# A change to a kernel

A Trainium2 kernel in raw Bass. Each change is traced through the code before it is run; then its result is given, and at the end why.

## The inputs

From the reference program:

~~~python
kernel_name = 'mk_seq_postln_d2_jaxref_r8_551b4a'
~~~

The reference program's inputs, by name, type and shape:

~~~text
L0_attn_x: float32 [4, 1024, 128]
L0_attn_W_dq: float32 [64, 128]
L0_attn_W_uq: float32 [128, 64]
L0_attn_W_dkv: float32 [64, 128]
L0_attn_W_uk: float32 [128, 64]
L0_attn_W_uv: float32 [128, 64]
L0_attn_W_o: float32 [128, 128]
L0_ffn_Wqkv: float32 [6, 128, 3072]
L0_ffn_q_scale: float32 [6, 64]
L0_ffn_k_scale: float32 [6, 64]
L0_ffn_Wo: float32 [6, 1024, 128]
L0_ffn_ln_g: float32 [6, 128]
L0_ffn_ln_b: float32 [6, 128]
L0_ffn_W1: float32 [6, 128, 682]
L0_ffn_b1: float32 [6, 682]
L0_ffn_W2: float32 [6, 341, 128]
L0_ffn_b2: float32 [6, 128]
L1_attn_dw_w: float32 [128, 1, 4]
L1_attn_dw_b: float32 [128]
L1_attn_pw_w: float32 [128, 128]
L1_attn_pw_b: float32 [128]
L1_attn_conv_gamma: float32 [128]
L1_attn_gru_gamma: float32 [128]
L1_attn_ff_gamma: float32 [128]
L1_attn_w_hg: float32 [4, 32, 96]
L1_attn_w_out: float32 [4, 48, 32]
L1_attn_w_gate: float32 [128, 341]
L1_attn_w_value: float32 [128, 341]
L1_attn_w_ff_out: float32 [341, 128]
L1_ffn_wqkv: float32 [2, 128, 1536]
L1_ffn_q_scale: float32 [2, 64]
L1_ffn_k_scale: float32 [2, 64]
L1_ffn_wo: float32 [2, 512, 128]
L1_ffn_ln_g: float32 [2, 128]
L1_ffn_ln_b: float32 [2, 128]
L1_ffn_w1: float32 [2, 128, 682]
L1_ffn_b1: float32 [2, 682]
L1_ffn_w2: float32 [2, 341, 128]
L1_ffn_b2: float32 [2, 128]
~~~

## The kernel

This version passes the check below. Parts that the changes do not touch are left out, as marked.

~~~python
from contextlib import ExitStack
import numpy as np
import concourse.bass as bass
from concourse import mybir
F32 = mybir.dt.float32
BF16 = mybir.dt.bfloat16
ALU = mybir.AluOpType
ACT = mybir.ActivationFunctionType
AX_X = mybir.AxisListType.X
ds = bass.ds
P = 128
SEQS, SEQ = 4, 1024
TOK = SEQS * SEQ
TILES = SEQ // P
HALF = 512
X0 = P
PAD = 3 * P
HD = 64
GH = 8
GW = GH * HD
SCRATCH = 10 * 1024
ARENA = 27 * 1024
LEAD = 4
MASKED = -1e30
OFF = -3e38
HID = int(P * 4 * 2 / 3)
HC = [114, 114, 113]
HO = [0, 114, 228]
NORM_EPS = 1e-5
MLA_HEADS, MLA_HD, MLA_LAT = 16, 8, 64
DI = 48
CONV = 4
LOCAL = {"L0": dict(layers=6, groups=2, window=32), "L1": dict(layers=2, groups=1, window=64)}
AHEAD = 3
ROPE_TILES = TILES + AHEAD
def after(n):
    return n + 1 + LEAD
class Machine:
# ... lines 39 to 42 left out
        sb = self.sb
        self.xa = sb("xa", [P, X0 + TOK + PAD])
        self.xb = sb("xb", [P, X0 + TOK])
        self.xres = sb("xres", [P, X0 + TOK])
        self.hn = sb("hn", [P, TOK + HALF])
        self.ident = sb("ident", [P, P])
# ... lines 49 to 52 left out
        self.ident_bf = sb("ident_bf", [P, P], BF16)
        self.arena = sb("arena", [P, ARENA])
        self.psum = ctx.enter_context(nc.psum_tensor("psum", [P, 8, HALF], F32))
    def sb(self, name, shape, dt=F32):
        return self.ctx.enter_context(self.nc.sbuf_tensor(name, shape, dt))
# ... lines 58 to 65 left out
    def sem(self, name):
        s = self.ctx.enter_context(self.nc.semaphore(name))
        self.sems.append(s)
        return s
    def settle(self, eng):
        eng.sem_inc(self.settled, 1)
    def phase_end(self):
        nums = sorted(s.num for s in self.sems)
        self.nc.all_engine_barrier(sems_to_clear=range(nums[0], nums[-1] + 1))
# ... lines 75 to 77 left out
        self.sq, at = m.carve(0, [P, 2, HALF])
        self.lnv, at = m.carve(at, [P, 2, HALF])
        self.y0, at = m.carve(at, [P, 2, HALF])
        self.t1, at = m.carve(at, [P, 2, HALF])
        self.t2, at = m.carve(at, [P, 2, HALF])
        self.t3, at = m.carve(at, [P, 2, HALF])
        self.un, at = m.carve(at, [P, 2, HALF])
        self.fl, at = m.carve(at, [P, 2, HALF])
# ... lines 86 to 96 left out
    def phase(self, kind, terms=None, src=None, gain=None, bias=None, out=None, out_at=0, out2=None, sp_work=None):
        nc, m, s = self.m.nc, self.m, self
        layer = kind == "layer"
# ... lines 100 to 108 left out
        def chunk(buf, n, at=X0):
# ... lines 110 to 201 left out
                def _(pool):
                    for n in range(CH):
                        pool.wait_ge(s.s_out, after(n))
                        nc.gpsimd.tensor_copy(chunk(out2, n, out_at), chunk(out, n, out_at))
        m.phase_end()
class Ffn:
    def __init__(self, m):
        self.m = m
        self.w1 = m.sb("ffn_w1", [P, 2 * HID])
        self.w2 = m.sb("ffn_w2", [HC[0], 3, P])
        self.vec = m.sb("ffn_vec", [P, 9])
        self.gate, at = m.carve(0, [HC[0], 3, HALF])
        self.u, at = m.carve(at, [HC[0], 3, HALF])
# ... lines 215 to 221 left out
    def load(self, sp, w1, w2, vec):
        sp.dma_start(self.w1[:, :], w1).then_inc(self.s_load, 16)
        sp.dma_start(self.w2[:, 0:2, :], w2[0:HO[2], :].rearrange("(c p) n -> p c n", c=2)).then_inc(self.s_load, 16)
        sp.dma_start(self.w2[0:HC[2], 2, :], w2[HO[2]:HID, :]).then_inc(self.s_load, 16)
        sp.dma_start(self.vec[:, :], vec).then_inc(self.s_load, 16)
        sp.wait_ge(self.s_load, 64)
    def phase(self, src, dst, func, sp_work=None, pool_work=None):
# ... lines 229 to 232 left out
        with nc.Block() as block:
# ... lines 234 to 260 left out
            def _(act):
                act.preload_act_table(func)
                act.sem_inc(s.s_gate, LEAD)
                with act.Fori(0, CH) as n:
                    for c in range(3):
                        act.wait_ge(s.s_gp, after(3 * n + c))
                        act.wait_ge(s.s_u, after(3 * (n - 1) + c))
                        nc.scalar.activation(s.gate[0:HC[c], c, :], gates[0:HC[c], c, :], func,
                                             bias=s.vec[0:HC[c], 6 + c:7 + c]).then_inc(s.s_gate, 1)
            @block.vector
            def _(dve):
                dve.sem_inc(s.s_u, LEAD)
                dve.sem_inc(s.s_x, LEAD)
                with dve.Fori(0, CH) as n:
                    for c in range(3):
# ... lines 276 to 278 left out
                        nc.vector.scalar_tensor_tensor(s.u[0:HC[c], c, :], avals[0:HC[c], c, :], s.vec[0:HC[c], 3 + c:4 + c],
                                                       s.gate[0:HC[c], c, :], ALU.add, ALU.mult).then_inc(s.s_u, 1)
                    dve.wait_ge(s.s_down, after(n))
                    here = ds(X0 + n * HALF, HALF)
                    nc.vector.scalar_tensor_tensor(dst[:, here], down, s.vec[:, 2:3], src[:, here],
                                                   ALU.add, ALU.add).then_inc(s.s_x, 1)
        m.phase_end()
class Windowed:
    U = 4
    def __init__(self, m):
        self.m = m
        sb, sem, U = m.sb, m.sem, self.U
        self.wqkv, top = m.carve(SCRATCH, [P, 2 * 3 * GW])
        self.wo, top = m.carve(top, [P, 8, P])
# ... lines 293 to 298 stand in the diff
        self.h, at = m.carve(0, [P, U, P])
        self.sq, at = m.carve(at, [P, 2 * GW])
        self.ssq = sb("att_ssq", [P, 2 * GH])
        self.lnv = sb("att_lnv", [P, 2 * GH])
        self.y0 = sb("att_y0", [P, 2 * GH])
        self.t1 = sb("att_t1", [P, 2 * GH])
        self.t2 = sb("att_t2", [P, 2 * GH])
        self.t3 = sb("att_t3", [P, 2 * GH])
        self.rinv = sb("att_rinv", [P, 2 * GH])
        self.qkn, at = m.carve(at, [P, 2, GW])
        self.qcos, at = m.carve(at, [P, GW])
        self.qsin, at = m.carve(at, [P, GW])
        self.kcos, at = m.carve(at, [P, GW])
        self.ksin, at = m.carve(at, [P, GW])
        self.qr, at = m.carve(at, [P, GW])
        self.kr, at = m.carve(at, [P, GW])
        self.qt, at = m.carve(at, [P, 4, P])
        self.kt, top = m.carve(top, [P, U, 4, 2, P])
        self.v, top = m.carve(top, [P, U, GH, HD])
        self.vc, top = m.carve(top, [P, 2, GH, HD])
        self.mx = sb("att_mx", [P, GH])
        self.e, at = m.carve(at, [P, 2, GH, P])
        self.et, at = m.carve(at, [P, GH, P])
        self.den = sb("att_den", [P, GH])
        self.rden = sb("att_rden", [P, GH])
        self.ot, at = m.carve(at, [P, 4, P])
        assert at <= SCRATCH
        self.s_tile_staged = sem("att_tile_staged")
        self.s_q_k_projected = sem("att_q_k_projected")
        self.s_v_projected = sem("att_v_projected")
        self.s_squared = sem("att_squared")
        self.s_squares_summed = sem("att_squares_summed")
        self.s_sums_clamped = sem("att_sums_clamped")
        self.s_sums_ln = sem("att_sums_ln")
        self.s_norm_guess = sem("att_norm_guess")
        self.s_newton1 = sem("att_newton1")
        self.s_newton2 = sem("att_newton2")
# ... lines 336 to 345 left out
        self.s_q_copied = sem("att_q_copied")
        self.s_k_copied = sem("att_k_copied")
        self.s_v_copied = sem("att_v_copied")
        self.s_scores = sem("att_scores")
        self.s_maxima = sem("att_maxima")
        self.s_less_maxima = sem("att_less_maxima")
        self.s_exp = sem("att_exp")
        self.s_weights_transposed = sem("att_weights_transposed")
        self.s_weights_copied = sem("att_weights_copied")
        self.s_values_weighted = sem("att_values_weighted")
        self.s_weights_summed = sem("att_weights_summed")
        self.s_reciprocals = sem("att_reciprocals")
        self.s_weights_divided = sem("att_weights_divided")
        self.s_output_copied = sem("att_output_copied")
        self.s_output_projected = sem("att_output_projected")
        self.s_output_added = sem("att_output_added")
        self.s_loaded = sem("att_loaded")
        self.s_tables_loaded = sem("att_tables_loaded")
    def load(self, sp, wqkv, wo, scale_qk):
        for dst, src in [(self.wqkv[:, 0:wqkv.shape[-1]], wqkv), (self.wo[:, 0:wo.shape[1], :], wo), (self.scale_qk[:, :, :], scale_qk)]:
            sp.dma_start(dst, src).then_inc(self.s_loaded, 16)
        sp.wait_ge(self.s_loaded, 16 * 3)
    def scale_tables(self, pool, loading=False):
        H2 = HD // 2
        if loading:
            pool.wait_ge(self.s_loaded, 16 * 3)
        for i, (side, swap) in enumerate([(0, False), (0, True), (1, False), (1, True)]):
# ... lines 373 to 377 left out
    def phase(self, G, W, sp_work=None):
        nc, m, s, U = self.m.nc, self.m, self, self.U
        NT = U // G
        BODIES = TILES // NT
        UNITS = SEQS * BODIES * U
        ps = m.psum
        p_qk, p_v = ps[:, 0:2, :], ps[:, 2, :]
        p_qt, p_kt = ps[:, 3, :], ps[:, 4, :]
        p_s = ps[:, 3:5, :]
        p_et = ps[:, 6:8, :]
        p_ot, p_wo = ps[:, 5, :], ps[:, 5, 0:P]
        H2 = HD // 2
# ... lines 390 to 393 left out
        def flat(ap):
            return ap.rearrange("p h t -> p (h t)")
        def split(k):
            return k // G, k % G
        def tile_of(j, k):
            return ds(j * NT + split(k)[0], 1)
# ... lines 400 to 408 left out
        def pe_v(pe, n, k):
            tile, g = split(k)
            pe.wait_ge(s.s_v_copied, after(n - 1))
            at = (2 * G + g) * GW
            nc.tensor.matmul(p_v, s.h[:, tile % NT, :], s.wqkv[:, at:at + GW], start=True, stop=True, skip_group_check=True).then_inc(s.s_v_projected, 1)
# ... lines 414 to 438 left out
        def pe_transpose_weights(pe, n, k):
            pe.wait_ge(s.s_weights_divided, after(n))
            for b in range(2):
                pe.wait_ge(s.s_weights_copied, after(2 * (n - 1) + b))
                for c in range(4):
                    mm = nc.tensor.transpose(p_et[:, b, c * P:(c + 1) * P], s.e[:, k % 2, 4 * b + c, :], m.ident[:, :])
                mm.then_inc(s.s_weights_transposed, 1)
# ... lines 446 to 455 left out
        def pe_project_out(pe, n, k):
            pe.wait_ge(s.s_output_copied, after(n))
            for c in range(4):
                mm = nc.tensor.matmul(p_wo, s.wo[:, 4 * split(k)[1] + c, :], s.ot[:, c, :], start=c == 0, stop=True, skip_group_check=True)
            mm.then_inc(s.s_output_projected, 1)
# ... lines 461 to 470 left out
        def act_squares(act, n):
            act.wait_ge(s.s_q_k_projected, after(n))
            act.wait_ge(s.s_squares_summed, after(n - 1))
            nc.scalar.activation(s.sq[:, :].rearrange("p (a c) -> p a c", a=2), p_qk, ACT.Square).then_inc(s.s_squared, 1)
        def act_guess(act, n):
            act.wait_ge(s.s_sums_clamped, after(n))
            nc.scalar.activation(s.lnv[:, :], s.ssq[:, :], ACT.Ln, scale=2.0 ** 16).then_inc(s.s_sums_ln, 1)
            act.wait_ge(s.s_sums_ln, after(n))
            act.wait_ge(s.s_norm_inverse, after(n - 1))
            nc.scalar.activation(s.y0[:, :], s.lnv[:, :], ACT.Exp, scale=-0.5, bias=8 * float(np.log(2.0))).then_inc(s.s_norm_guess, 1)
        def act_qk(act, n, k):
            act.wait_ge(s.s_q_k_transposed, after(n))
            act.wait_ge(s.s_scores, after(n - 1))
            nc.scalar.activation(flat(s.qt[:, :, :]), p_qt, ACT.Copy).then_inc(s.s_q_copied, 1)
            src = p_kt.rearrange("p (c t) -> p c t", c=4)
            nc.scalar.activation(s.kt[0:HD, k % U, :, 0, :], src[0:HD], ACT.Copy)
            nc.scalar.activation(s.kt[HD:P, k % U, :, 1, :], src[HD:P], ACT.Copy).then_inc(s.s_k_copied, 1)
        def act_v(act, n, k):
            act.wait_ge(s.s_v_projected, after(n))
            act.wait_ge(s.s_values_weighted, after(n - 2))
            act.wait_ge(s.s_v_copied, after(n - 1))
            nc.scalar.activation(s.vc[P - W:P, k % 2, :, :], s.v[P - W:P, (k - G) % U, :, :], ACT.Copy)
            nc.scalar.activation(s.vc[0:P - W, k % 2, :, :], heads(p_v)[0:P - W], ACT.Copy)
            nc.scalar.activation(s.v[:, k % U, :, :], heads(p_v), ACT.Copy).then_inc(s.s_v_copied, 1)
        def act_exp(act, n, k):
            act.wait_ge(s.s_less_maxima, after(n))
            nc.scalar.activation(s.e[:, k % 2, :, :], s.e[:, k % 2, :, :], ACT.Exp).then_inc(s.s_exp, 1)
        def act_weights(act, n):
            act.wait_ge(s.s_values_weighted, after(n - 1))
            for b in range(2):
                act.wait_ge(s.s_weights_transposed, after(2 * n + b))
                nc.scalar.activation(flat(s.et[:, 4 * b:4 * b + 4, :]), p_et[:, b, :], ACT.Copy).then_inc(s.s_weights_copied, 1)
        def act_out(act, n):
            act.wait_ge(s.s_values_weighted, after(n))
            act.wait_ge(s.s_output_projected, after(n - 1))
            nc.scalar.activation(flat(s.ot[:, :, :]), p_ot, ACT.Copy).then_inc(s.s_output_copied, 1)
        def dve_sums(dve, n):
            dve.wait_ge(s.s_squared, after(n))
            dve.wait_ge(s.s_newton1, after(n - 1))
            nc.vector.reduce_sum(s.ssq[:, :], heads(s.sq[:, :]), AX_X).then_inc(s.s_squares_summed, 1)
# ... lines 511 to 578 left out
        def pool_divide(pool, n, k):
            pool.wait_ge(s.s_reciprocals, after(n))
            nc.gpsimd.tensor_tensor(s.e[:, k % 2, :, :], s.e[:, k % 2, :, :], s.rden[:, :].unsqueeze(2).to_broadcast([P, GH, P]),
                                    ALU.mult).then_inc(s.s_weights_divided, 1)
        with nc.Block() as block:
# ... lines 584 to 642 left out
            def _(dve):
# ... lines 644 to 656 left out
                with dve.Fori(0, SEQS) as seq:
                    with dve.Fori(0, BODIES) as j:
                        for k in range(U):
                            bi = seq * BODIES + j
# ... lines 661 to 669 left out
            def _(pool):
                for x in (s.s_sums_clamped, s.s_newton1, s.s_newton2, s.s_newton3, s.s_norm_inverse, s.s_k_cos, s.s_k_sin, s.s_k_rotated, s.s_weights_divided):
                    pool.sem_inc(x, LEAD)
                pool.sem_inc(s.s_output_copied, LEAD - 1)
                nc.gpsimd.memset(s.ot[:, :, :], 0.0).then_inc(s.s_output_copied, 1)
# ... lines 675 to 680 left out
                pool_divide(pool, 0, 0)
                with pool.Fori(0, SEQS) as seq:
                    with pool.Fori(0, BODIES) as j:
                        for k in range(U):
                            n = (seq * BODIES + j) * U + k
                            pool_rotate(pool, n + 2, j, k + 2)
# ... lines 687 to 692 stand in the diff
    TERMS = 6 * MLA_HD
    HB = 4
    UNITS = SEQS * MLA_HEADS // HB
    VW = MLA_HD + 1
    RING = (0, 1, 7)
    WEIGH = 6
    QUADS = [(0, b) for b in range(4)] + [(1, b) for b in range(8)]
    PIECES = [(3, 0), (2, 0), (1, 0), (0, 0), (7, 0), (7, 1), (6, 0), (5, 0), (4, 0), (6, 1), (5, 1), (4, 1)]
    def __init__(self, m):
        self.m = m
        sem = m.sem
        self.qs, at = self.wide(0)
        self.ks, at = self.wide(at)
        self.e, at = m.carve(at, [P, 8, HALF])
        self.oc, at = m.carve(at, [P, 2, HALF])
        self.y, at = m.carve(at, [P, TILES, P])
        self.mx0, at = m.carve(at, [P, 16])
        self.mxp, at = m.carve(at, [P, 2, 16])
        self.mx1, at = m.carve(at, [P, 16])
        self.rden, at = m.carve(at, [P, 4, self.HB])
        stage, at = self.bf(at, 2 * HALF)
        self.stage = stage.rearrange("p (s t) -> p s t", s=2)
        self.w = {}
        top = 0
        for name, rows in (("dq", 64), ("uqT", 64), ("dkv", 64), ("uk", P), ("uv", P), ("oT", P), ("aT", P), ("a", P),
                           ("keT", 64), ("kw", P), ("ve", 64), ("vw", P)):
            ap, top = m.carve(top, [P, P])
            self.w[name] = ap[0:rows]
        self.part, top = self.bf(top, 2 * 3 * HALF)
        self.rest, top = m.carve(top, [P, 2, HALF])
        self.rest2, top = m.carve(top, [P, 2, HALF])
        self.xt, top = m.carve(top, [P, SEQ])
# ... lines 725 to 727 left out
        self.s_weights_copied = sem("mla_weights_copied")
# ... lines 729 to 745 left out
        self.s_scores = sem("mla_scores")
        self.s_exp = sem("mla_exp")
        self.s_values_weighted = sem("mla_values_weighted")
        self.s_weighed_copied = sem("mla_weighed_copied")
        self.s_reciprocals = sem("mla_reciprocals")
# ... lines 751 to 753 left out
        ap, at = self.bf(at, MLA_HEADS // 2 * SEQ)
# ... lines 755 to 761 left out
            def _(sp):
                for name in ("dq", "uqT", "dkv", "uk", "uv", "oT"):
                    sp.dma_start(w[name][:, 0:widths.get(name, P)], t["mla_" + name]).then_inc(s.s_weights_loaded, 16)
# ... lines 765 to 773 left out
            def _(dve):
                for i, (name, a, _) in enumerate(steps):
                    dve.wait_ge(s.s_weights_multiplied, i + 1)
                    nc.vector.tensor_copy(w[name], m.psum[0:widths.get(a, P), 0, 0:P]).then_inc(s.s_weights_copied, 1)
# ... lines 778 to 780 left out
        scale = float(MLA_HD) ** -0.5
# ... lines 782 to 853 left out
    def attention(self, scratch):
        nc, m, s = self.m.nc, self.m, self
        HB, U, K, SPAN = self.HB, self.UNITS, len(self.QUADS), TILES // 2
        ps, row = m.psum, self.TERMS
# ... lines 858 to 860 left out
            def _(dve):
                nc.vector.memset(s.ks[32:64, :, :], 1.0)
                nc.vector.memset(ps[:, self.WEIGH, :], 0.0)
            @block.gpsimd
            def _(pool):
                nc.gpsimd.memset(s.ks[96:P, :, :], 1.0)
# ... lines 867 to 1124 left out
class Gru:
# ... lines 1126 to 1128 left out
        sb, sem = m.sb, m.sem
        self.taps, top = m.carve(SCRATCH, [P, CONV, P])
# ... lines 1131 to 1160 left out
            def _(sp):
                for dst, name in ((s.pwt, "gru_pwT"), (s.cols[:, 0:9], "gru_cols"), (s.w_hg, "gru_hg"), (s.w_out, "gru_out")):
                    sp.dma_start(dst, t[name]).then_inc(s.s_loaded, 16)
# ... lines 1164 to 1173 left out
            def _(pe):
                pe.wait_ge(s.s_loaded, 64)
                nc.tensor.matmul(m.psum[:, 0, 0:1], s.pwt[:, :], s.cols[:, 4:5], start=True, stop=True).then_inc(s.s_bias_product, 1)
# ... lines 1177 to 1205 left out
    def recurrence(self):
        nc, m, s, R = self.m.nc, self.m, self, self.ROWS
        hid, gate, down = m.psum[0:R, 0:2, :], m.psum[0:R, 2:4, :], m.psum[:, 4:6, :]
        with nc.Block() as block:
# ... lines 1210 to 1245 left out
            def _(dve):
                for x in (s.s_hidden_floor, s.s_hidden_value, s.s_values, s.s_states, s.s_added):
                    dve.sem_inc(x, LEAD)
                def add(n, half):
                    dve.wait_ge(s.s_states_projected, after(n))
                    here = ds(X0 + n * HALF, HALF)
                    nc.vector.tensor_tensor(m.xa[:, here], down[:, half, :], m.xb[:, here], ALU.add).then_inc(s.s_added, 1)
                with dve.Fori(0, SEQS) as seq:
                    for half in range(2):
# ... lines 1255 to 1259 left out
                        nc.vector.scalar_tensor_tensor(s.v[:, :, :], hid, 0.0, s.g[:, :, :], ALU.max, ALU.add).then_inc(s.s_hidden_value, 1)
                        dve.wait_ge(s.s_hidden_value, after(n))
                        dve.wait_ge(s.s_sigmoid_gate, after(n))
                        nc.vector.tensor_tensor(s.g[:, :, :], s.v[:, :, :], s.sg[:, :, :], ALU.mult).then_inc(s.s_values, 1)
# ... lines 1264 to 1267 left out
                        for c in range(2):
                            ins = nc.vector.tensor_tensor_scan(s.h[:, half, c, :], s.a[:, c, :], s.g[:, c, :],
                                                               0.0 if half == 0 else s.h[:, 0, c, HALF - 1:HALF], ALU.mult, ALU.add)
                        ins.then_inc(s.s_states, 1)
                        add(n, half)
        m.phase_end()
def shape_constants():
# ... lines 1275 to 1279 left out
    out = {"squares": np.concatenate(parts, 1).astype(f)}
    i = np.arange(P)
    for name, c in LOCAL.items():
        W = c["window"]
        lag = i[:, None] - i[None, :]
        own = np.where((lag >= 0) & (lag <= W), 0, MASKED)
# ... lines 1286 to 1291 stand in the diff
        t = np.arange(SEQ, dtype=f)
        freqs = t[:, None] * inv_freq[None, :]
        base = ((half + f(0.4 * HD)) / f(1.4 * HD)).astype(f)
        power = ((t - f(SEQ // 2)) / f(W // 2)).astype(f)
        scale = (base[None, :] ** power[:, None]).astype(f)
        cos, sin = np.cos(freqs).astype(f), np.sin(freqs).astype(f)
        tabs = []
# ... lines 1299 to 1302 left out
    keep = np.ones((P, ROPE_TILES), f)
# ... lines 1304 to 1310 left out
def ffn_vectors(gain, bias, b2, b1):
    import numpy as np
    L = gain.shape[0]
# ... lines 1314 to 1319 left out
def local_layout(d, pre, up):
    import numpy as np
    qk = np.stack([d[f"{pre}_ffn_q_scale"], d[f"{pre}_ffn_k_scale"]], 1)
    names = ("Wqkv", "Wo", "W1", "b1", "W2", "b2") if up else ("wqkv", "wo", "w1", "b1", "w2", "b2")
    wqkv, wo, w1, b1, w2, b2 = (d[f"{pre}_ffn_{n}"] for n in names)
# ... lines 1325 to 1331 left out
def gru_layout(d):
# ... lines 1333 to 1337 left out
    wo = np.zeros((2 * DI, 2, P), np.float32)
    for h in range(heads):
        pair, col = h // 2, (h % 2) * DI
        hg[h * hd:(h + 1) * hd, pair, col:col + DI] = g["w_hg"][h, :, 0:DI]
        hg[h * hd:(h + 1) * hd, 2 + pair, col:col + DI] = g["w_hg"][h, :, DI:]
        wo[col:col + DI, pair, h * hd:(h + 1) * hd] = g["w_out"][h]
    return {"gru_pwT": g["pw_w"].T, "gru_cols": cols, "gru_hg": hg, "gru_out": wo,
            "gru_w1": np.concatenate([g["w_value"], g["w_gate"]], 1), "gru_w2": g["w_ff_out"], "gru_vec": np.zeros((P, 9), np.float32)}
def build(nc, t, out, stages=("mla", "L0", "gru", "L1")):
# ... lines 1347 to 1352 stand in the diff
        halves = m.arena[:, 0:6 * P]
        zeroed = m.sem("zeroed")
        with nc.Block() as block:
            @block.sync
            def _(sp):
                n = 0
                for dst, src in [(m.ident, 0), (m.center, 1), (m.center_a, 2), (m.center_b, 3), (m.mean, 4)]:
                    sp.dma_start(dst[:, :], t["squares"][:, src * P:(src + 1) * P]).then_inc(loaded, 16)
                sp.dma_start(att.keep[:, :], t["keep"]).then_inc(loaded, 16)
                sp.dma_start(halves, t["halves"]).then_inc(loaded, 16)
                sp.dma_start(m.xa[:, X0:X0 + TOK], t["xT"]).then_inc(loaded, 16)
                sp.dma_start(m.xres[:, X0:X0 + TOK], t["xT"]).then_inc(loaded, 16)
# ... lines 1365 to 1378 left out
        def family_load(pre):
            def load(sp):
                sp.dma_start(att.rope[:, :, :, :], t["rope_" + pre]).then_inc(att.s_tables_loaded, 16)
                sp.dma_start(m.hn[:, 0:masks], t["masks_" + pre]).then_inc(att.s_tables_loaded, 16)
                att.load(sp, *(ap[0] for ap in family_arrays(pre)))
                sp.wait_ge(att.s_tables_loaded, 32)
            return load
        def windowed_family(pre):
            c = LOCAL[pre]
            G, L = c["groups"], c["layers"]
            def load(layer):
                return lambda sp: att.load(sp, *(ap[ds(layer, 1)][0] for ap in family_arrays(pre)))
            with nc.Block() as block:
                @block.scalar
                def _(act):
                    nc.scalar.activation(att.mask[:, :], m.hn[:, 0:P], ACT.Copy)
# ... lines 1395 to 1409 stand in the diff
        def outer_norm(sp_work=None):
            norm.phase("layer", terms=[(m.center, m.xres, False), (m.center, m.xa, False)], out=m.xa, out_at=X0, out2=m.xres, sp_work=sp_work)
        if "mla" in stages:
            mla.weights(t)
            mla.projections(scratch)
            mla.attention(scratch)
            norm.phase("layer", terms=[(m.center, m.xres, False), (m.center, m.xb, False)], out=m.xa, out_at=X0, out2=m.xres,
                       sp_work=family_load("L0"))
# ... lines 1418 to 1428 left out
                def _(sp):
                    ffn.load(sp, t["gru_w1"], t["gru_w2"], t["gru_vec"])
# ... lines 1431 to 1441 left out
        with nc.Block() as block:
            @block.sync
            def _(sp):
                sp.dma_start(out, m.xa[:, X0:X0 + TOK]).then_inc(stored, 16)
                sp.wait_ge(stored, 16)
def host_arrays(d):
# ... lines 1448 to 1454 stand in the diff
              "mla_uk": d["L0_attn_W_uk"], "mla_uv": d["L0_attn_W_uv"], "mla_oT": d["L0_attn_W_o"].T})
    a.update(shape_constants())
    return {k: np.ascontiguousarray(v) for k, v in a.items()}
def kernel(**inputs):
    import concourse.bacc as bacc
    from concourse.bass_utils import run_bass_kernel_spmd
# ... lines 1461 to 1467 left out
~~~

## The check

Each version is built for the chip and then run in the instruction-level simulator with its race detector on. The run must end, and the outputs must be finite and agree with the reference within bounds. A version can fail by a data race, a semaphore race, a deadlock, NaN or inf, wrong values, a read of memory that it has not written, or a refusal by the build. The simulator fills memory that was never written with NaN and refuses most reads of bytes that still belong to an earlier tile.

## Change 1, to the kernel above

~~~diff
--- before.py
+++ after.py
@@ -293,6 +293,7 @@
         self.scale_qk = sb("att_scale_qk", [P, 2, HD])
         self.rope, top = m.carve(top, [P, 4, ROPE_TILES, HD])
         self.rope_l, top = m.carve(top, [P, 4, ROPE_TILES, HD])
+        self.tables_end = top
         self.mask = sb("att_mask", [P, P], BF16)
         self.mask_p = sb("att_mask_prior", [P, ROPE_TILES, HD], BF16)
         self.keep = sb("att_keep", [P, ROPE_TILES])
@@ -687,6 +688,403 @@
                             pool_clamp(pool, n + 3)
                             pool_newton(pool, n + 3)
                             pool_divide(pool, n + 1, k + 1)
+        m.phase_end()
+class Banded:
+    U = 4
+    G = 2
+    NT = 2
+    W = 32
+    BLOCKS = P // 32
+    def __init__(self, m, att):
+        self.m, self.att = m, att
+        sb, sem = m.sb, m.sem
+        top = att.tables_end
+        self.kt, top = m.carve(top, [P, 3 * 1024])
+        self.vt, top = m.carve(top, [P, self.U, 2, 4, HD])
+        self.vs, top = m.carve(top, [P, 2, 2, 4, HD])
+        self.h, at = m.carve(0, [P, self.NT, P])
+        self.sq, at = m.carve(at, [P, 2 * GW])
+        self.cos, at = m.carve(at, [P, 2, GW])
+        self.sin, at = m.carve(at, [P, 2, GW])
+        self.qkr, at = m.carve(at, [P, 2, GW])
+        self.qt, at = m.carve(at, [P, 4, P])
+        self.e, at = m.carve(at, [P, 2, 4, P])
+        self.et, at = m.carve(at, [P, 4, P])
+        self.ot, at = m.carve(at, [P, 4, P])
+        assert at <= SCRATCH
+        self.ssq, self.lnv, self.y0, self.t1, self.t2, self.rinv = att.ssq, att.lnv, att.y0, att.t1, att.t2, att.rinv
+        self.mx, self.den, self.rden = att.mx, att.den, att.rden
+        self.s_tile_staged = sem("band_tile_staged")
+        self.s_projected = sem("band_q_k_projected")
+        self.s_squared = sem("band_squared")
+        self.s_cos = sem("band_cos")
+        self.s_roped = sem("band_roped")
+        self.s_squares_summed = sem("band_squares_summed")
+        self.s_sums_clamped = sem("band_sums_clamped")
+        self.s_sums_ln = sem("band_sums_ln")
+        self.s_guess = sem("band_guess")
+        self.s_newton1 = sem("band_newton1")
+        self.s_newton2 = sem("band_newton2")
+        self.s_inverse = sem("band_inverse")
+        self.s_rotated = sem("band_rotated")
+        self.s_normalised = sem("band_normalised")
+        self.s_transposed = sem("band_q_k_transposed")
+        self.s_q_copied = sem("band_q_copied")
+        self.s_k_copied = sem("band_k_copied")
+        self.s_scores = sem("band_scores")
+        self.s_maxima = sem("band_maxima")
+        self.s_less_maxima = sem("band_less_maxima")
+        self.s_exp = sem("band_exp")
+        self.s_weights_summed = sem("band_weights_summed")
+        self.s_reciprocals = sem("band_reciprocals")
+        self.s_weights_divided = sem("band_weights_divided")
+        self.s_weights_transposed = sem("band_weights_transposed")
+        self.s_weights_copied = sem("band_weights_copied")
+        self.s_v_projected = sem("band_v_projected")
+        self.s_v_copied = sem("band_v_copied")
+        self.s_v_shifted = [sem(f"band_v_shifted{i}") for i in range(2)]
+        self.s_values_weighted = sem("band_values_weighted")
+        self.s_output_copied = sem("band_output_copied")
+        self.s_output_projected = sem("band_output_projected")
+        self.s_output_added = sem("band_output_added")
+    def phase(self, sp_work=None):
+        nc, m, s, att = self.m.nc, self.m, self, self.att
+        U, G, NT, NB = self.U, self.G, self.NT, self.BLOCKS
+        BODIES = TILES // NT
+        UNITS = SEQS * BODIES * U
+        H2 = HD // 2
+        SHIFTS = 16 * 6
+        ps = m.psum
+        p_qk, p_v, p_qt, p_kt, p_et = ps[:, 0:2, :], ps[:, 2, :], ps[:, 3, :], ps[:, 4, :], ps[:, 7, :]
+        p_wo = ps[:, 2, 0:P]
+        p_s = ps[:, 5:7, 0:GW // 2].rearrange("p b (c t) -> p b c t", t=HD)
+        def flat(ap):
+            return ap.rearrange("p h t -> p (h t)")
+        def split(k):
+            return k // G, k % G
+        def tile_of(j, k):
+            return ds(j * NT + split(k)[0], 1)
+        def k_place(k, block):
+            tile, g = split(k % U)
+            b = (tile * NB + block) % (NT * NB)
+            return 1024 * g + 512 * (b % 2) + 128 * (b // 2)
+        def pe_qk(pe, bi, k):
+            n = bi * U + k
+            tile, g = split(k)
+            pe.wait_ge(s.s_tile_staged, after(bi * NT + tile))
+            pe.wait_ge(s.s_squared, after(n - 1))
+            pe.wait_ge(s.s_roped, after(n - 1))
+            for side in range(2):
+                at = (side * G + g) * GW
+                mm = nc.tensor.matmul(ps[:, side, :], s.h[:, tile % NT, :], att.wqkv[:, at:at + GW], start=True, stop=True, skip_group_check=True)
+            mm.then_inc(s.s_projected, 1)
+        def pe_transpose(pe, n):
+            pe.wait_ge(s.s_normalised, after(n))
+            pe.wait_ge(s.s_q_copied, after(n - 1))
+            pe.wait_ge(s.s_k_copied, after(n - 1))
+            for side, bank in ((0, p_qt), (1, p_kt)):
+                for c in range(4):
+                    mm = nc.tensor.transpose(bank[:, c * P:(c + 1) * P], s.qkr[:, side, c * P:(c + 1) * P], m.ident[:, :])
+            mm.then_inc(s.s_transposed, 1)
+        def pe_scores(pe, n, j, k):
+            pe.wait_ge(s.s_less_maxima, after(n - 1))
+            pe.wait_ge(s.s_output_copied, after(n - 2))
+            pe.wait_ge(s.s_q_copied, after(n))
+            pe.wait_ge(s.s_k_copied, after(n))
+            m.settle(pe)
+            for p in range(2):
+                nc.tensor.matmul(ps[:, 5 + p, 0:GW // 2], m.ident_bf[:, :], att.mask_p[:, tile_of(j, k), :].to_broadcast([P, 4, HD]),
+                                 start=True, stop=True, skip_group_check=True)
+            for c in range(4):
+                for b in range(NB):
+                    even, odd = (b, b - 1) if b % 2 == 0 else (b - 1, b)
+                    at, to = k_place(k, even), k_place(k, odd)
+                    step = to - at
+                    for p in range(2):
+                        rows = slice(HD * p, HD * (p + 1))
+                        keys = s.kt[rows, at + 32 * c:at + 32 * c + 2 * step].rearrange("p (s x) -> p s x", s=2)[:, :, 0:32]
+                        mm = nc.tensor.matmul(ps[32 * b:32 * (b + 1), 5 + p, HD * c:HD * (c + 1)], s.qt[rows, c, 32 * b:32 * (b + 1)], keys,
+                                              start=False, stop=True, skip_group_check=True)
+            mm.then_inc(s.s_scores, 1)
+        def pe_transpose_weights(pe, n, k):
+            pe.wait_ge(s.s_weights_divided, after(n))
+            pe.wait_ge(s.s_weights_copied, after(n - 1))
+            for c in range(4):
+                mm = nc.tensor.transpose(p_et[:, c * P:(c + 1) * P], s.e[:, k % 2, c, :], m.ident[:, :])
+            mm.then_inc(s.s_weights_transposed, 1)
+        def pe_v(pe, n, k):
+            tile, g = split(k)
+            pe.wait_ge(s.s_v_copied, after(n - 1))
+            pe.wait_ge(s.s_output_added, after(n - 2))
+            for b in range(2):
+                for p in range(2):
+                    at = (2 * G + g) * GW + p * GW // 2
+                    mm = nc.tensor.matmul(ps[HD * p:HD * (p + 1), 2, b * GW // 2:(b + 1) * GW // 2], s.h[:, tile % NT, HD * b:HD * (b + 1)],
+                                          att.wqkv[:, at:at + GW // 2], start=True, stop=True, skip_group_check=True)
+            mm.then_inc(s.s_v_projected, 1)
+        def pe_values(pe, n, bi, k):
+            pe.wait_ge(s.s_v_copied, after(n))
+            pe.wait_ge(s.s_v_shifted[k % 2], SHIFTS * after(bi * (U // 2) + k // 2))
+            pe.wait_ge(s.s_weights_copied, after(n))
+            pe.wait_ge(s.s_output_copied, after(n - 1))
+            pe.wait_ge(s.s_less_maxima, after(n + 1))
+            m.settle(pe)
+            for c in range(4):
+                for b in range(NB):
+                    for p in range(2):
+                        rows, out = slice(HD * p, HD * (p + 1)), slice(HD * (b % 2), HD * (b % 2 + 1))
+                        v = s.vt[rows, k % U, b // 2, c, :] if b % 2 else s.vs[rows, k % 2, b // 2, c, :]
+                        at = GW // 2 + HD * c + 32 * (b // 2)
+                        mm = nc.tensor.matmul(ps[out, 5 + p, at:at + 32], v, s.et[rows, c, 32 * b:32 * (b + 1)], start=True, stop=True, skip_group_check=True)
+            mm.then_inc(s.s_values_weighted, 1)
+        def pe_project_out(pe, n, k):
+            pe.wait_ge(s.s_output_copied, after(n))
+            pe.wait_ge(s.s_v_copied, after(n + 1))
+            for c in range(4):
+                mm = nc.tensor.matmul(p_wo, att.wo[:, 4 * split(k)[1] + c, :], s.ot[:, c, :], start=c == 0, stop=True, skip_group_check=True)
+            mm.then_inc(s.s_output_projected, 1)
+        def act_stage(act, bi, j, k):
+            tile = split(k)[0]
+            slot = tile % NT
+            col = X0 + (bi * NT + tile) * P
+            act.wait_ge(s.s_v_projected, after(bi * U + k - U + G - 1))
+            m.settle(act)
+            nc.scalar.activation(s.h[0:64, slot, :], m.xa[0:64, ds(col, P)], ACT.Copy)
+            nc.scalar.activation(s.h[64:P, slot, 1:P], m.xa[64:P, ds(col, P - 1)], ACT.Copy)
+            nc.scalar.activation(s.h[64:P, slot, 0:1], m.xa[64:P, ds(col - 1, 1)], ACT.Copy,
+                                 scale=att.keep[64:P, tile_of(j, k)]).then_inc(s.s_tile_staged, 1)
+        def act_squares(act, n):
+            act.wait_ge(s.s_projected, after(n))
+            act.wait_ge(s.s_squares_summed, after(n - 1))
+            nc.scalar.activation(s.sq[:, :].rearrange("p (a c) -> p a c", a=2), p_qk, ACT.Square).then_inc(s.s_squared, 1)
+        def act_guess(act, n):
+            act.wait_ge(s.s_sums_clamped, after(n))
+            act.wait_ge(s.s_guess, after(n - 1))
+            nc.scalar.activation(s.lnv[:, :], s.ssq[:, :], ACT.Ln, scale=2.0 ** 16).then_inc(s.s_sums_ln, 1)
+            act.wait_ge(s.s_sums_ln, after(n))
+            act.wait_ge(s.s_inverse, after(n - 1))
+            nc.scalar.activation(s.y0[:, :], s.lnv[:, :], ACT.Exp, scale=-0.5, bias=8 * float(np.log(2.0))).then_inc(s.s_guess, 1)
+        def act_qk(act, n, k):
+            act.wait_ge(s.s_transposed, after(n))
+            act.wait_ge(s.s_scores, after(n - 1))
+            nc.scalar.activation(flat(s.qt[:, :, :]), p_qt, ACT.Copy).then_inc(s.s_q_copied, 1)
+            src = p_kt.rearrange("p (c i s t) -> p c i s t", c=4, i=2, s=2)
+            for slot in range(2):
+                at = k_place(k, slot)
+                ins = nc.scalar.activation(s.kt[:, at:at + 256].rearrange("p (i c t) -> p c i t", i=2, c=4), src[:, :, :, slot, :], ACT.Copy)
+            ins.then_inc(s.s_k_copied, 1)
+        def act_exp(act, n, k):
+            act.wait_ge(s.s_less_maxima, after(n))
+            nc.scalar.activation(s.e[:, k % 2, :, :], s.e[:, k % 2, :, :], ACT.Exp).then_inc(s.s_exp, 1)
+        def act_weights(act, n):
+            act.wait_ge(s.s_weights_transposed, after(n))
+            act.wait_ge(s.s_values_weighted, after(n - 1))
+            nc.scalar.activation(flat(s.et[:, :, :]), p_et, ACT.Copy).then_inc(s.s_weights_copied, 1)
+        def act_v(act, n, k):
+            act.wait_ge(s.s_v_projected, after(n))
+            act.wait_ge(s.s_values_weighted, after(n - 2))
+            nc.scalar.activation(s.vt[:, k % U, :, :, :].rearrange("p b c d -> p (b c d)"), p_v, ACT.Copy).then_inc(s.s_v_copied, 1)
+        def act_out(act, n):
+            act.wait_ge(s.s_values_weighted, after(n))
+            act.wait_ge(s.s_output_projected, after(n - 1))
+            for p in range(2):
+                for odd in range(2):
+                    dst = s.ot[HD * p:HD * (p + 1), :, :].rearrange("p c (i o t) -> p c i o t", i=2, o=2)[:, :, :, odd, :]
+                    src = ps[HD * odd:HD * (odd + 1), 5 + p, GW // 2:GW].rearrange("p (c i t) -> p c i t", c=4, i=2)
+                    ins = nc.scalar.activation(dst, src, ACT.Copy)
+            ins.then_inc(s.s_output_copied, 1)
+        def dve_rope(dve, n, j, k):
+            dve.wait_ge(s.s_squared, after(n))
+            dve.wait_ge(s.s_rotated, after(n - 1))
+            src = p_qk.rearrange("p a (h d) -> p a h d", d=HD)
+            tabs = att.rope_l[:, :, tile_of(j, k), :].rearrange("p (a f) t d -> p a f (t d)", a=2)
+            nc.vector.tensor_tensor(s.cos[:, :, :].rearrange("p a (h d) -> p a h d", d=HD), src,
+                                    tabs[:, :, 0, :].unsqueeze(2).to_broadcast([P, 2, GH, HD]), ALU.mult).then_inc(s.s_cos, 1)
+            to = s.sin[:, :, :].rearrange("p a (h d) -> p a h d", d=HD)
+            for a in range(2):
+                ins = nc.vector.tensor_tensor(to[:, :, :, a * H2:(a + 1) * H2], src[:, :, :, (1 - a) * H2:(2 - a) * H2],
+                                              tabs[:, :, 1, a * H2:(a + 1) * H2].unsqueeze(2).to_broadcast([P, 2, GH, H2]), ALU.mult)
+            ins.then_inc(s.s_roped, 1)
+        def dve_sums(dve, n):
+            dve.wait_ge(s.s_squared, after(n))
+            dve.wait_ge(s.s_newton1, after(n - 1))
+            nc.vector.reduce_sum(s.ssq[:, :], s.sq[:, :].rearrange("p (h d) -> p h d", d=HD), AX_X).then_inc(s.s_squares_summed, 1)
+            dve.wait_ge(s.s_squares_summed, after(n))
+            nc.vector.tensor_scalar(s.ssq[:, :], s.ssq[:, :], 1e-24, None, ALU.max).then_inc(s.s_sums_clamped, 1)
+        def dve_newton(dve, n):
+            dve.wait_ge(s.s_guess, after(n))
+            dve.wait_ge(s.s_newton2, after(n - 1))
+            nc.vector.tensor_tensor(s.t1[:, :], s.ssq[:, :], s.y0[:, :], ALU.mult).then_inc(s.s_newton1, 1)
+            dve.wait_ge(s.s_newton1, after(n))
+            dve.wait_ge(s.s_inverse, after(n - 1))
+            nc.vector.scalar_tensor_tensor(s.t2[:, :], s.t1[:, :], -0.5, s.y0[:, :], ALU.mult, ALU.mult).then_inc(s.s_newton2, 1)
+            dve.wait_ge(s.s_newton2, after(n))
+            dve.wait_ge(s.s_normalised, after(n - 1))
+            nc.vector.scalar_tensor_tensor(s.rinv[:, :], s.t2[:, :], 1.5, s.y0[:, :], ALU.add, ALU.mult).then_inc(s.s_inverse, 1)
+        def dve_maxima(dve, n, k):
+            dve.wait_ge(s.s_scores, after(n))
+            dve.wait_ge(s.s_less_maxima, after(n - 1))
+            mx = s.mx[:, :].rearrange("p (b c) -> p b c", b=2)
+            nc.vector.reduce_max(mx, p_s, AX_X).then_inc(s.s_maxima, 1)
+            dve.wait_ge(s.s_maxima, after(n))
+            dve.wait_ge(s.s_weights_transposed, after(n - 2))
+            to = s.e[:, k % 2, :, :].rearrange("p c (b t) -> p b c t", b=2)
+            nc.vector.tensor_tensor(to, p_s, mx.unsqueeze(3).to_broadcast([P, 2, 4, HD]), ALU.subtract).then_inc(s.s_less_maxima, 1)
+        def dve_weight_sums(dve, n, k):
+            dve.wait_ge(s.s_exp, after(n))
+            dve.wait_ge(s.s_reciprocals, after(n - 1))
+            nc.vector.reduce_sum(s.den[:, :], flat(s.e[:, k % 2, :, :]).rearrange("p (h t) -> p h t", t=HD), AX_X).then_inc(s.s_weights_summed, 1)
+            dve.wait_ge(s.s_weights_summed, after(n))
+            dve.wait_ge(s.s_weights_divided, after(n - 1))
+            nc.vector.reciprocal(s.rden[:, :], s.den[:, :]).then_inc(s.s_reciprocals, 1)
+        def dve_add(dve, n, bi, k):
+            tile, g = split(k)
+            dve.wait_ge(s.s_output_projected, after(n))
+            here = ds(X0 + (bi * NT + tile) * P, P)
+            if g:
+                dve.wait_ge(s.s_output_added, after(n - 1))
+            nc.vector.tensor_tensor(m.xb[:, here], p_wo, (m.xb if g else m.xa)[:, here], ALU.add).then_inc(s.s_output_added, 1)
+        def pool_rotate(pool, n):
+            pool.wait_ge(s.s_roped, after(n))
+            pool.wait_ge(s.s_transposed, after(n - 1))
+            nc.gpsimd.tensor_tensor(flat(s.qkr[:, :, :]), flat(s.cos[:, :, :]), flat(s.sin[:, :, :]), ALU.add).then_inc(s.s_rotated, 1)
+        def pool_normalise(pool, n):
+            pool.wait_ge(s.s_inverse, after(n))
+            pool.wait_ge(s.s_rotated, after(n))
+            qk = flat(s.qkr[:, :, :]).rearrange("p (h d) -> p h d", d=HD)
+            nc.gpsimd.tensor_tensor(qk, qk, s.rinv[:, :].unsqueeze(2).to_broadcast([P, 2 * GH, HD]), ALU.mult).then_inc(s.s_normalised, 1)
+        def pool_divide(pool, n, k):
+            pool.wait_ge(s.s_reciprocals, after(n))
+            e = flat(s.e[:, k % 2, :, :]).rearrange("p (h t) -> p h t", t=HD)
+            nc.gpsimd.tensor_tensor(e, e, s.rden[:, :].unsqueeze(2).to_broadcast([P, GH, HD]), ALU.mult).then_inc(s.s_weights_divided, 1)
+        def sp_shift(sp, n, k):
+            k %= U
+            before = (k - G) % U
+            sp.wait_ge(s.s_v_copied, after(n))
+            m.settle(sp)
+            sp.wait_ge(s.s_values_weighted, after(n - 2))
+            m.settle(sp)
+            for p in range(2):
+                first, second = slice(HD * p, HD * p + 32), slice(HD * p + 32, HD * (p + 1))
+                sp.dma_start(s.vs[first, k % 2, :, :, :], s.vt[first, k, :, :, :]).then_inc(s.s_v_shifted[k % 2], 16)
+                sp.dma_start(s.vs[second, k % 2, 1, :, :], s.vt[second, k, 0, :, :]).then_inc(s.s_v_shifted[k % 2], 16)
+                sp.dma_start(s.vs[second, k % 2, 0, :, :], s.vt[second, before, 1, :, :]).then_inc(s.s_v_shifted[k % 2], 16)
+        with nc.Block() as block:
+            @block.sync
+            def _(sp):
+                sp.sem_inc(s.s_v_shifted[0], SHIFTS * LEAD)
+                sp.sem_inc(s.s_v_shifted[1], SHIFTS * LEAD)
+                if sp_work:
+                    sp_work(sp)
+                sp_shift(sp, 0, 0)
+                with sp.Fori(0, SEQS) as seq:
+                    with sp.Fori(0, BODIES) as j:
+                        for k in range(U):
+                            sp_shift(sp, (seq * BODIES + j) * U + k + 1, k + 1)
+                sp.wait_ge(s.s_v_shifted[0], SHIFTS * after(UNITS // 2))
+            @block.tensor
+            def _(pe):
+                for x in (s.s_projected, s.s_transposed, s.s_scores, s.s_weights_transposed, s.s_v_projected, s.s_values_weighted):
+                    pe.sem_inc(x, LEAD)
+                pe.sem_inc(s.s_output_projected, LEAD - 1)
+                pe_qk(pe, 0, 0)
+                pe_qk(pe, 0, 1)
+                pe_transpose(pe, 0)
+                pe_qk(pe, 0, 2)
+                pe_scores(pe, 0, 0, 0)
+                pe_transpose(pe, 1)
+                pe_v(pe, 0, 0)
+                with pe.Fori(0, SEQS) as seq:
+                    with pe.Fori(0, BODIES) as j:
+                        for k in range(U):
+                            bi = seq * BODIES + j
+                            n = bi * U + k
+                            pe_qk(pe, bi, k + 3)
+                            pe_scores(pe, n + 1, j, k + 1)
+                            pe_project_out(pe, n - 1, k - 1)
+                            pe_transpose_weights(pe, n, k)
+                            pe_transpose(pe, n + 2)
+                            pe_v(pe, n + 1, k + 1)
+                            pe_values(pe, n, bi, k)
+                pe_project_out(pe, UNITS - 1, U - 1)
+            @block.scalar
+            def _(act):
+                for x in (s.s_tile_staged, s.s_squared, s.s_sums_ln, s.s_guess, s.s_q_copied, s.s_k_copied, s.s_exp, s.s_weights_copied, s.s_v_copied):
+                    act.sem_inc(x, LEAD)
+                act_stage(act, 0, 0, 0)
+                act.preload_act_table_set("natural_log_exp_and_others")
+                act_squares(act, 0)
+                act_guess(act, 0)
+                act_squares(act, 1)
+                act_qk(act, 0, 0)
+                act_guess(act, 1)
+                act_stage(act, 0, 0, 2)
+                act_squares(act, 2)
+                act_exp(act, 0, 0)
+                act_qk(act, 1, 1)
+                act_v(act, 0, 0)
+                act_guess(act, 2)
+                with act.Fori(0, SEQS) as seq:
+                    with act.Fori(0, BODIES) as j:
+                        for k in range(U):
+                            bi = seq * BODIES + j
+                            n = bi * U + k
+                            if (k + 3) % G == 0:
+                                act_stage(act, bi, j, k + 3)
+                            act_squares(act, n + 3)
+                            act_exp(act, n + 1, k + 1)
+                            act_weights(act, n)
+                            act_qk(act, n + 2, k + 2)
+                            act_v(act, n + 1, k + 1)
+                            act_guess(act, n + 3)
+                            act_out(act, n)
+            @block.vector
+            def _(dve):
+                for x in (s.s_cos, s.s_roped, s.s_squares_summed, s.s_sums_clamped, s.s_newton1, s.s_newton2, s.s_inverse, s.s_maxima,
+                          s.s_less_maxima, s.s_weights_summed, s.s_reciprocals):
+                    dve.sem_inc(x, LEAD)
+                dve.sem_inc(s.s_output_added, LEAD - 1)
+                dve_rope(dve, 0, 0, 0)
+                dve_sums(dve, 0)
+                dve_newton(dve, 0)
+                dve_rope(dve, 1, 0, 1)
+                dve_sums(dve, 1)
+                dve_newton(dve, 1)
+                dve_maxima(dve, 0, 0)
+                dve_rope(dve, 2, 0, 2)
+                dve_weight_sums(dve, 0, 0)
+                dve_sums(dve, 2)
+                with dve.Fori(0, SEQS) as seq:
+                    with dve.Fori(0, BODIES) as j:
+                        for k in range(U):
+                            bi = seq * BODIES + j
+                            n = bi * U + k
+                            dve_newton(dve, n + 2)
+                            dve_maxima(dve, n + 1, k + 1)
+                            dve_rope(dve, n + 3, j, k + 3)
+                            dve_add(dve, n - 1, bi, k - 1)
+                            dve_weight_sums(dve, n + 1, k + 1)
+                            dve_sums(dve, n + 3)
+                dve_add(dve, UNITS - 1, SEQS * BODIES - 1, U - 1)
+            @block.gpsimd
+            def _(pool):
+                for x in (s.s_rotated, s.s_normalised, s.s_weights_divided):
+                    pool.sem_inc(x, LEAD)
+                pool.sem_inc(s.s_output_copied, LEAD - 1)
+                nc.gpsimd.memset(s.ot[:, :, :], 0.0).then_inc(s.s_output_copied, 1)
+                pool_rotate(pool, 0)
+                pool_normalise(pool, 0)
+                pool_rotate(pool, 1)
+                pool_normalise(pool, 1)
+                pool_divide(pool, 0, 0)
+                pool_rotate(pool, 2)
+                with pool.Fori(0, SEQS) as seq:
+                    with pool.Fori(0, BODIES) as j:
+                        for k in range(U):
+                            n = (seq * BODIES + j) * U + k
+                            pool_normalise(pool, n + 2)
+                            pool_divide(pool, n + 1, k + 1)
+                            pool_rotate(pool, n + 3)
         m.phase_end()
 class Mla:
     PART_Q, PART_K = [0, 0, 1, 0, 2, 1], [0, 1, 0, 2, 0, 1]
@@ -1286,6 +1684,13 @@
         prior = np.full((P, ROPE_TILES, HD), OFF)
         prior[0:W, :, 0:W] = np.where(i[:W, None] <= i[None, :W], 0, MASKED)[:, None, :]
         prior[:, [0, TILES]] = OFF
+        if W == 32:
+            b, k = i // 32, np.arange(HD)
+            own = (k[None, :] // 32) == (b[:, None] % 2)
+            after_query, before_window = k[None, :] % 32 > i[:, None] % 32, k[None, :] % 32 < i[:, None] % 32
+            prior[:, :, :] = np.where(np.where(own, after_query, before_window), MASKED, 0)[:, None, :]
+            prior[0:32, [0, TILES], 32:64] = OFF
+            own = np.zeros((P, P))
         out["masks_" + name] = np.concatenate([own, prior.reshape(P, -1)], 1).astype(f)
         half = np.arange(0, HD, 2, dtype=f)
         inv_freq = (f(1.0) / f(10000.0) ** (half / f(HD))).astype(f)
@@ -1347,6 +1752,7 @@
     with ExitStack() as ctx:
         m = Machine(nc, ctx)
         norm, ffn, att, mla, gru = Norm(m), Ffn(m), Windowed(m), Mla(m), Gru(m)
+        band = Banded(m, att)
         loaded = ctx.enter_context(nc.semaphore("loaded"))
         stored = ctx.enter_context(nc.semaphore("stored"))
         scratch = nc.dram_tensor("parts", (2, 3, P, TOK), BF16, kind="Internal").ap()
@@ -1395,15 +1801,23 @@
                     nc.scalar.activation(att.mask_p[:, :, :], m.hn[:, P:masks].rearrange("p (t d) -> p t d", d=HD), ACT.Copy)
                 @block.vector
                 def _(dve):
-                    nc.vector.memset(att.kt[:, :, :, :, :], 0.0)
-                    nc.vector.memset(att.v[:, :, :, :], 0.0)
+                    if G == Banded.G:
+                        nc.vector.memset(band.kt[:, :], 0.0)
+                        nc.vector.memset(band.vt[:, :, :, :, :], 0.0)
+                    else:
+                        nc.vector.memset(att.kt[:, :, :, :, :], 0.0)
+                        nc.vector.memset(att.v[:, :, :, :], 0.0)
                     nc.vector.memset(m.hn[:, TOK:TOK + HALF], 0.0)
                 @block.gpsimd
                 def _(pool):
                     att.scale_tables(pool)
             m.phase_end()
             with nc.Fori(0, L) as layer:
-                att.phase(G, c["window"], sp_work=lambda sp: ffn.load(sp, *(t[pre + "_" + n][ds(layer, 1)][0] for n in ("w1", "w2", "vec"))))
+                load_ffn = lambda sp: ffn.load(sp, *(t[pre + "_" + n][ds(layer, 1)][0] for n in ("w1", "w2", "vec")))
+                if G == Banded.G:
+                    band.phase(sp_work=load_ffn)
+                else:
+                    att.phase(G, c["window"], sp_work=load_ffn)
                 norm.phase("layer", terms=[(m.center_a, m.xb, False), (m.center_b, m.xb, True)], gain=ffn.vec[:, 0:1],
                            bias=ffn.vec[:, 1:2], out=m.hn)
                 ffn.phase(m.xb, m.xa, ACT.Gelu, sp_work=load(layer + 1), pool_work=lambda pool: att.scale_tables(pool, loading=True))
@@ -1448,7 +1862,9 @@
     import numpy as np
     d = {k: np.asarray(v) for k, v in d.items()}
     a = {"xT": d["L0_attn_x"].reshape(TOK, P).T}
-    a.update(local_layout(d, "L0", True))
+    w = d["L0_ffn_Wqkv"].reshape(LOCAL["L0"]["layers"], P, 3, 2, 4, 2, HD)
+    w = np.concatenate([w[:, :, 0:2], w[:, :, 2:3].transpose(0, 1, 2, 3, 5, 4, 6).reshape(w[:, :, 2:3].shape)], 2)
+    a.update(local_layout(d | {"L0_ffn_Wqkv": w.reshape(d["L0_ffn_Wqkv"].shape)}, "L0", True))
     a.update(local_layout(d, "L1", False))
     a.update(gru_layout(d))
     a.update({"mla_dq": d["L0_attn_W_dq"], "mla_uqT": d["L0_attn_W_uq"].T, "mla_dkv": d["L0_attn_W_dkv"],
~~~

### Trace

1. The diff, in order.
- `tables_end = top` names the arena offset after `rope_l`.
- `Banded` adds arena tiles `kt`, `vt`, `vs`, scratch tiles, 34 semaphores, and a phase using all eight PSUM banks.
- The mask hunk rebuilds `prior` for W == 32 and zeroes `own`.
- `build` constructs `band`.
- The family block memsets `band.kt` and `band.vt`, and L0 calls `band.phase`.
- `host_arrays` permutes the V columns of `L0_ffn_Wqkv`.

2. Space. Scratch takes 256+1024+1024+1024+1024+512+1024+512+512 = 6912 words, under 10240. Above `tables_end` the new tiles take 3072+2048+1024 = 6144 words. The old `kt`, `v`, `vc` take 4096+2048+1024 = 7168 from the same offset. L0 and L1 use that area in turn, and each family memsets its own tiles first. It fits.

3. Does the key ring index correctly? `k_place` gives 1024g + 512(b%2) + 128(b//2), with b modulo 8. For tile 0, block 0, even is 0 and odd is -1, which becomes 7: offsets 0 and 896, step 896. With g=1, c=3 the slice ends at 1024+96+1792 = 2912, inside 3072. Block 2 gives 128 and 512, step 384; tile 1 block 0 gives 256 and 640, step 384. Every step is positive. `act_qk` writes 256 words per parity as (i c t), matching these offsets. The memset covers every first read.

4. Does the mask match? Row block b has its own keys in half b%2. Own keys are masked where k%32 > i%32; prior keys where k%32 < i%32, which is lag above 32. At a sequence start only rows 0:32, columns 32:64 are OFF, the half block 0 takes from block 7. Unit n+1 at j=3, k+1=4 indexes tile 8 = TILES, also OFF. Each row keeps its diagonal, so no sum is zero.

5. Head and value layout. V columns become (p, c, d) from (c, p, d), and `pe_v` reads `p * GW // 2`. Rows HD*p hold 64 tokens of pair b. Odd query blocks use `vt` pair b//2. Even ones use `vs`: first half the same pair, second half the previous pair's odd block, from `before` for pair 0. The three DMAs per p fill all of `vs`; unit 0 reads `vt[2]`, memset to zero. `e` has (p, 64 keys) per c, so its transpose gives `et[rows p, c, queries]`. `act_out` maps i=b//2, o=b%2 back to token order. Layouts agree.

6. Shift counting. Six DMAs add 96, and the start is 384. Unit 0 waits 96·5 = 480 on sem 0; unit 1 waits 480 on sem 1; unit 30 waits 96·20; unit 63 waits 96·36 on sem 1. Could a later DMA fill an earlier wait? Shift n+2 waits `s_values_weighted` of n, which waited for shift n's full count. Each sem has one unit in flight, as the Trainium skill's DMA page requires. Shift 64 waits `s_v_copied` 69, supplied by `act_v` 64, and the last wait 96·37 drains it.

7. Can `act_v(n)` overwrite `vt` under a DMA? Slot n%4 was read by shifts n-4 and n-2. `act_v` waits values n-2, which waited for shift n-2. Ordered. `vs` is likewise guarded by values n-2.

8. Banks 0 and 1. ACT squares and DVE rope both read them; rope waits `s_squared`, and `pe_qk` waits both `s_squared` and `s_roped`. Bank 2: `pe_project_out(n-1)` waits `s_v_copied` of n, and `pe_v(n+1)` waits `s_output_added` of n-1, so ACT and DVE readers never meet a PE write. Banks 3 and 4 wait both copies; bank 7 waits `s_weights_copied`.

9. Banks 5 and 6 hold scores in columns 0:256 and outputs in 256:512. The Trainium skill's PSUM page says different columns of one bank still collide. `pe_values(n)` waits `s_less_maxima` of n+1, so DVE is finished with scores n+1. `pe_scores(n+2)` waits `s_output_copied` of n. ACT output reads thus precede the next DVE maxima.

10. Accumulation bits. The mask matmul has start=True over all partitions and columns 0:256; each score matmul then adds once. Value matmuls clear bits with start=True, but scores n+1 are already consumed and outputs never accumulate. Do two row tiles share a bank? Rows HD*p always go to bank 5+p, in scores and values alike. `m.settle(pe)` precedes both; its effect on the race detector's order is not needed for this.

11. Scratch reuse. `h` slot for unit n waits V projection n-3, the last unit of the tile two back; PE matmuls complete in order. `qkr` waits `s_transposed` n-1, `cos`/`sin` wait `s_rotated` n-1, `qt` waits scores n-1, `e` waits weight transpose n-2, `et` values n-1, `ot` projection n-1. `s_cos` is never awaited; the later DVE instruction carrying `s_roped` follows it on a strict FIFO queue.

12. Norm chain. `t1` = ssq·y0, `t2` = -0.5·t1·y0, `rinv` = (t2+1.5)·y0: one Newton step. `ssq` waits newton1 n-1, `lnv` waits guess n-1, `y0` and `t2` wait inverse n-1, `t1` newton2 n-1, `rinv` normalised n-1. Scaling after rotation is legal because the factor is per head.

13. Deadlock. Prologue: qk0, squares0, rope0, guess0, normalise0, transpose0, then qk1 and qk2, scores0, transpose1, v0; each wait has its producer earlier. In trip n PE needs divided(n) and guess(n+2), both made in trip n-1. Values(n) needs ACT weights(n), which follows exp(n+1), which needs scores(n+1), issued earlier by PE. No cycle. Trip 63 asks for tile 33: `xa` ends at 4608 against 128+34·128 = 4480.

14. The trip n=-1 add reads `xb[:, 0:128]`. Whoever fills that pad is in left-out lines; projection -1 reads the memset `ot`. `output_added` goes 3 to 4 and `output_projected` 3 to 4, matching the waits.

15. Operands: GpSimd touches only SBUF, DVE takes one PSUM input, access patterns have at most three free dims, and DMAs keep partitions in dim 0. `act_out` moves partitions between starts 0 and 64.

16. Weighing: no fault was followed to a failure. The riskiest access is the shared use of banks 5 and 6, closed by `pe.wait_ge(s.s_less_maxima, after(n + 1))` with `s_output_copied, after(n - 2)`. The left-out table and pad lines leave some doubt. The forecast is a pass.

Verdict before the run: it passes the check (chance of passing: 77 in 100).

### Result

The version passed the check. It also gave the right result on a Trainium2 chip.

## Why change 1 passed

A near version failed with a semaphore race:

~~~text
SemaphoreRace: SP (I-12357) increments semaphore 226:band_v_shifted from 480 to 496 and is not ordered after PE (I-12612)'s wait for it >= 480, which can be met by SP (I-12327) (incremented it to 400), SP (I-12328) (incremented it to 416), SP (I-12329) (incremented it to 432), SP (I-12330) (incremented it to 448), SP (I-12331) (incremented it to 464), SP (I-12332) (incremented it to 480) and also by SP (I-12328) (incremented it to 416), SP (I-12329) (incremented it to 432), SP (I-12330) (incremented it to 448), SP (I-12331) (incremented it to 464), SP (I-12332) (incremented it to 480) and this update: on hardware the wait may pass after either.
~~~

From that version to this one:

~~~diff
--- before.py
+++ after.py
@@ -743,5 +743,5 @@
         self.s_v_projected = sem("band_v_projected")
         self.s_v_copied = sem("band_v_copied")
-        self.s_v_shifted = sem("band_v_shifted")
+        self.s_v_shifted = [sem(f"band_v_shifted{i}") for i in range(2)]
         self.s_values_weighted = sem("band_values_weighted")
         self.s_output_copied = sem("band_output_copied")
@@ -823,7 +823,7 @@
                                           att.wqkv[:, at:at + GW // 2], start=True, stop=True, skip_group_check=True)
             mm.then_inc(s.s_v_projected, 1)
-        def pe_values(pe, n, k):
+        def pe_values(pe, n, bi, k):
             pe.wait_ge(s.s_v_copied, after(n))
-            pe.wait_ge(s.s_v_shifted, SHIFTS * after(n))
+            pe.wait_ge(s.s_v_shifted[k % 2], SHIFTS * after(bi * (U // 2) + k // 2))
             pe.wait_ge(s.s_weights_copied, after(n))
             pe.wait_ge(s.s_output_copied, after(n - 1))
@@ -967,11 +967,12 @@
             for p in range(2):
                 first, second = slice(HD * p, HD * p + 32), slice(HD * p + 32, HD * (p + 1))
-                sp.dma_start(s.vs[first, k % 2, :, :, :], s.vt[first, k, :, :, :]).then_inc(s.s_v_shifted, 16)
-                sp.dma_start(s.vs[second, k % 2, 1, :, :], s.vt[second, k, 0, :, :]).then_inc(s.s_v_shifted, 16)
-                sp.dma_start(s.vs[second, k % 2, 0, :, :], s.vt[second, before, 1, :, :]).then_inc(s.s_v_shifted, 16)
+                sp.dma_start(s.vs[first, k % 2, :, :, :], s.vt[first, k, :, :, :]).then_inc(s.s_v_shifted[k % 2], 16)
+                sp.dma_start(s.vs[second, k % 2, 1, :, :], s.vt[second, k, 0, :, :]).then_inc(s.s_v_shifted[k % 2], 16)
+                sp.dma_start(s.vs[second, k % 2, 0, :, :], s.vt[second, before, 1, :, :]).then_inc(s.s_v_shifted[k % 2], 16)
         with nc.Block() as block:
             @block.sync
             def _(sp):
-                sp.sem_inc(s.s_v_shifted, SHIFTS * LEAD)
+                sp.sem_inc(s.s_v_shifted[0], SHIFTS * LEAD)
+                sp.sem_inc(s.s_v_shifted[1], SHIFTS * LEAD)
                 if sp_work:
                     sp_work(sp)
@@ -981,5 +982,5 @@
                         for k in range(U):
                             sp_shift(sp, (seq * BODIES + j) * U + k + 1, k + 1)
-                sp.wait_ge(s.s_v_shifted, SHIFTS * after(UNITS))
+                sp.wait_ge(s.s_v_shifted[0], SHIFTS * after(UNITS // 2))
             @block.tensor
             def _(pe):
@@ -1005,5 +1006,5 @@
                             pe_transpose(pe, n + 2)
                             pe_v(pe, n + 1, k + 1)
-                            pe_values(pe, n, k)
+                            pe_values(pe, n, bi, k)
                 pe_project_out(pe, UNITS - 1, U - 1)
             @block.scalar
~~~

The most fragile place is the count of shift DMAs. Unit 0 adds 6·16 = 96 to a preset 96·4 = 384, reaching 480. `sp_shift` for unit 1 waits on `s_values_weighted, after(n - 2)`, that is 4, which the preset already meets, so the shifts of units 0 and 1 can be in flight together.

The near version put both on one semaphore. The message shows this: SP (I-12357) raises it from 480 to 496 while PE (I-12612) waits for 480. One of unit 1's increments could stand in for a missing one of unit 0, and `vs` could be read before its data landed. The Trainium skill's DMA page states the rule, one semaphore per in-flight slot, and reports stale reads on trn2.

This version increments `s.s_v_shifted[k % 2]`, and PE waits on the same parity for `SHIFTS * after(bi * (U // 2) + k // 2)`. The next user of semaphore 0 is unit 2. Its shift waits for `s_values_weighted` of unit 0, and `pe_values` produces that only after its wait for 480. The same chain holds for every n and n+2. The last wait, 96·37 = 3552, equals 384 + 33·96 on semaphore 0, so unit 64's extra shift is drained as well.

The trace in hindsight. The forecast was right. Step 6 decided it, with correct counts 480, 96·20, 96·36 and 96·37, though step 16 ranked banks 5 and 6 as riskiest.

Step 2 is false: "each family memsets its own tiles first". Only `band.kt` and `band.vt` (or `att.kt` and `att.v`) are cleared. `vs` gets no memset; its six DMAs write it before each read, as step 5 found.

Step 13 is false in order: "transpose0, then qk1 and qk2". PE issues qk0, qk1, transpose0, qk2; qk1 waits only for the staging of tile 0, squares 0 and rope 0, so no cycle follows.

Step 14 rested on left-out pad lines, and step 10 left `m.settle` unread. The simulator result settles these for the check, and the chip run gave the right values.

To carry over. When DMAs for a double-buffered tile signal PE, check whether the next unit's DMAs can start both before PE's wait for this unit has passed and before this unit's own DMAs have completed; if so, either order the next unit's DMAs after that wait or give each in-flight slot its own semaphore, whose count, preset and final drain must then follow that slot's units only.
